# A change to a kernel

A Trainium2 kernel in Tile for eight cores. Each change is traced through the code before it is run; then its result is given, and at the end why.

## The inputs

From the reference program:

~~~python
kernel_name = 'mk_adaln_d1_jaxref_r4_47b42b'
~~~

The reference program's inputs, by name, type and shape, before any split over the cores:

~~~text
L0_attn_input_: bfloat16 [4, 512, 512]
L0_attn_in_proj_w: bfloat16 [3136, 512]
L0_attn_conv1d_weight: bfloat16 [2048, 1, 4]
L0_attn_conv1d_bias: bfloat16 [2048]
L0_attn_z_bias: bfloat16 [1024]
L0_attn_D: bfloat16 [64]
L0_attn_out_proj_w: bfloat16 [512, 1024]
L0_ffn_weight: bfloat16 [512, 512]
L0_ffn_bias: bfloat16 [512]
L0_c: bfloat16 [4, 512]
L0_wmod: bfloat16 [512, 3072]
~~~

## The kernel

This version passes the check below. Parts that the changes do not touch are left out, as marked.

~~~python
import numpy as np
import ml_dtypes
import concourse.bass as bass
import concourse.tile as tile
from concourse import mybir
from concourse.libnrt import ArmIdentity
from concourse.kernels.custom_comms.operand import get_peer_info
F32 = mybir.dt.float32
BF = mybir.dt.bfloat16
AF = mybir.ActivationFunctionType
OP = mybir.AluOpType
ET = mybir.EngineType
NARMS = 128
BIG = 1.0e30
def input_shard_spec():
    ab = ("core_a", "core_b")
    return {
        "L0_attn_input_": (ab, None, None),
        "L0_c": (ab, None),
    }
I32 = mybir.dt.int32
def _consts():
    bf = ml_dtypes.bfloat16
    i = np.arange(128)
    same = (i[:, None] // 64) == (i[None, :] // 64)
# ... lines 26 to 31 left out
    ohe = np.zeros((64, 4, 128), np.float32)
# ... lines 33 to 36 left out
    roh = np.zeros((16, 8, 64), np.float32)
    for r in range(16):
        roh[r, r % 8, :] = 1.0
    lc = np.zeros((68, 2, 64), np.float32)
    for k in range(64):
        lc[k, :, k + 1:] = 0.0
        for z in range(64):
            if z > k:
                lc[k, :, z] = -BIG
    for cp in range(2):
        for hl in range(2):
            lc[64 + cp * 2 + hl, cp, :] = -1.0
    return f32c, ohe.reshape(64, 512).astype(bf), roh.reshape(16, 512).astype(bf), lc.reshape(68, 128).astype(bf)
def kernel(tc, ins, outs):
    nc = tc.nc
    x_d = ins["L0_attn_input_"]
    w_d = ins["L0_attn_in_proj_w"]
    cw_d = ins["L0_attn_conv1d_weight"]
# ... lines 55 to 57 left out
    wo_d = ins["L0_attn_out_proj_w"]
    wf_d = ins["L0_ffn_weight"]
# ... lines 60 to 66 left out
    roh_d = nc.inline_tensor(roh_np)
    lc_d = nc.inline_tensor(lc_np)
    scr = nc.dram_tensor("s_scr", (64, 512), BF)
    par_s = nc.sync.partition_id() % 2
    par_g = nc.gpsimd.partition_id() % 2
    par_p = nc.tensor.partition_id() % 2
    ds = bass.ds
# ... lines 74 to 76 left out
    def peer(arm, r):
        base = arm.logical - arm.logical % 8
        return get_peer_info(arm.pa, by_logical[base + r].pa)
    from contextlib import ExitStack
    with ExitStack() as es:
        sb = es.enter_context(tc.sbuf_pool(name="sb", bufs=1))
        wk = es.enter_context(tc.sbuf_pool(name="wk", bufs=2))
        ek = es.enter_context(tc.sbuf_pool(name="ek", bufs=4))
        ps = es.enter_context(tc.psum_pool(name="ps", bufs=8))
        rg = sb.tile([128, 2, 4, 128], BF, name="rg")
        fin = sb.tile([128, 8, 2, 512], BF, name="fin")
        cc = es.enter_context(tc.collective(replica_groups=groups, shared_outs=[rg[:], fin[:]], sems=5))
        es.enter_context(tc.manual_schedule(engines={ET.PE, ET.Activation, ET.DVE, ET.SP, ET.Pool}))
        def pf(name):
            return ps.tile([128, 512], F32, name=name, tag="b")
        def pb(name):
            return ps.tile([128, 1024], BF, name=name, tag="b")
        V, A, G = nc.vector, nc.scalar, nc.gpsimd
        x = sb.tile([128, 4, 512], BF, name="x", tag="m_x")
        x_v = x_d[0].rearrange("(t p) d -> p t d", p=128)
        cT = sb.tile([128, 4], BF, name="cT")
        A.dma_start(out=cT[:], in_=c_d[0].rearrange("(k p) -> p k", p=128))
        nc.sync.dma_start(out=x[:, 0:2], in_=x_v[:, 0:2])
        nc.sync.dma_start(out=x[:, 2:4], in_=x_v[:, 2:4])
        wn = sb.tile([128, 12, 512], BF, name="wn", tag="m_wn")
        wdt = sb.tile([32, 512], BF, name="wdt")
        def wload(dst, base, blocks, step):
            nc.sync.dma_start(
                out=dst,
                in_=w_d[ds(base + par_s * step, blocks * 128), :].rearrange("(b p) d -> p b d", p=128),
            )
        wm1 = sb.tile([128, 4, 1024], BF, name="wm1", tag="m_w1")
        wm_v = wm_d.rearrange("(k p) e -> p k e", p=128)
        nc.sync.dma_start(out=wm1[:, 0:2], in_=wm_v[:, 0:2, 0:1024])
        nc.sync.dma_start(out=wm1[:, 2:4], in_=wm_v[:, 2:4, 0:1024])
        wload(wn[:, 0:4, :], 0, 4, 512)
        nc.sync.dma_start(out=wdt[:], in_=w_d[ds(3072 + par_s * 32, 32), :])
        f32c = sb.tile([128, 512], F32, name="f32c")
        nc.sync.dma_start(out=f32c[:], in_=f32c_d[:, :])
        tri = f32c[:, 0:128]
        striu = f32c[:, 128:256]
        wload(wn[:, 4:6, :], 1024, 2, 256)
        wload(wn[:, 6:8, :], 1536, 2, 256)
        wload(wn[:, 8:12, :], 2048, 4, 512)
        R = sb.tile([84, 16, 512], BF, name="R")
        L = sb.tile([84, 16, 128], BF, name="L")
        nc.sync.dma_start(out=R[68:84], in_=roh_d[:, :].unsqueeze(1).to_broadcast([16, 16, 512]))
        lc_t = sb.tile([68, 128], BF, name="lc")
        nc.sync.dma_start(out=lc_t[:], in_=lc_d[:, :])
        ohe_t = sb.tile([64, 4, 128], BF, name="ohe")
        nc.sync.dma_start(out=ohe_t[:].rearrange("p g m -> p (g m)"), in_=ohe_d[:, :])
        cw = sb.tile([128, 8, 4], BF, name="cw")
        cbt = sb.tile([128, 8], BF, name="cbt")
        zbt = sb.tile([128, 4], BF, name="zbt")
        ident = sb.tile([128, 128], BF, name="ident")
        G.memset(ident[:], 1.0)
        G.affine_select(out=ident[:], in_=ident[:], pattern=[[-1, 128]], compare_op=OP.is_equal,
                        fill=0.0, base=0, channel_multiplier=1)
# ... lines 135 to 141 left out
        G.dma_start(out=zbt[:], in_=zb_d[ds(par_g * 512, 512)].rearrange("(b p) -> p b", p=128))
        Db = sb.tile([128, 32], BF, name="Db")
        G.dma_start(out=Db[:], in_=D_d[ds(par_g * 32, 32)].partition_broadcast(128))
        fbt = sb.tile([128, 4], BF, name="fbt")
        G.dma_start(out=fbt[:], in_=fb_d[:].rearrange("(b p) -> p b", p=128))
        raw = sb.tile([128, 8, 515], BF, name="raw")
        G.memset(raw[:, :, 0:3], 0.0)
        dg = sb.tile([128, 32, 128], BF, name="dg")
        VCONV = (1, 3, 5)
        GCONV = ()
        for (o, n) in ((4, 1), (0, 1), (6, 2), (2, 1)):
            G.affine_select(
                out=dg[:, o * 4:(o + n) * 4, :],
                in_=cw[:, o:o + n, :].rearrange("p b k -> p (b k)").unsqueeze(2).to_broadcast([128, n * 4, 128]),
                pattern=[[0, n * 4], [-1, 128]], compare_op=OP.is_equal, fill=0.0, base=0,
                channel_multiplier=1,
            )
        cbf = sb.tile([128, 8], F32, name="cbf")
        G.tensor_copy(out=cbf[:], in_=cbt[:])
        cwf = sb.tile([128, 8, 4], F32, name="cwf")
        G.tensor_copy(out=cwf[:], in_=cw[:])
        half = sb.tile([128, 4], F32, name="half")
        G.memset(half[:], -0.5)
        zbf = sb.tile([128, 4], F32, name="zbf")
        G.tensor_copy(out=zbf[:], in_=zbt[:])
        Xp = sb.tile([128, 4, 16, 64], BF, name="Xp")
        G.memset(Xp[:], 0.0)
        wmg = sb.tile([128, 4, 1024], BF, name="wmg")
        nc.sync.dma_start(out=wmg[:, :, 0:512], in_=wm_v[:, :, 1024:1536])
        nc.sync.dma_start(out=wmg[:, :, 512:1024], in_=wm_v[:, :, 2560:3072])
        won = sb.tile([128, 2, 4, 512], BF, name="won")
        wo_v = wo_d.rearrange("(b p) e -> p b e", p=128)
        nc.sync.dma_start(out=won[:, 0], in_=wo_v[:, :, ds(par_s * 512, 512)])
        nc.sync.dma_start(out=won[:, 1], in_=wo_v[:, :, ds((1 - par_s) * 512, 512)])
        wfn = sb.tile([128, 4, 512], BF, name="wfn")
        nc.sync.dma_start(out=wfn[:], in_=wf_d.rearrange("(b p) e -> p b e", p=128))
        wmb = sb.tile([128, 4, 1024], BF, name="wmb")
        nc.sync.dma_start(out=wmb[:], in_=wm_v[:, :, 1536:2560])
        xm = sb.tile([128, 2, 512], BF, name="xm")
        for r in range(2):
            nc.sync.dma_start(out=xm[:, r, :], in_=x_d[0, ds(r * 256 + par_s * 128, 128), :])
        scT = sb.tile([128, 4], BF, name="scT")
        A.activation(out=scT[:], in_=cT[:], func=AF.Silu)
        def rsqrt(mv, n, nm):
            y = sb.tile([128, n], F32, name="ry" + nm)
            m = sb.tile([128, n], F32, name="rm" + nm)
            V.tensor_scalar(out=m[:], in0=mv[:, :, 0], scalar1=-1.0, scalar2=None, op0=OP.mult)
            G.tensor_scalar(out=y[:], in0=mv[:, :, 1], scalar1=1e-5, scalar2=None, op0=OP.add)
            G.tensor_tensor(out=y[:], in0=y[:], in1=half[:, 0:n], op=OP.pow)
            G.tensor_tensor(out=m[:], in0=m[:], in1=y[:], op=OP.mult)
            return y, m
        def rsqrt_v(mv, n, nm):
            v, y, t, q, m = (sb.tile([128, n], F32, name=f"r{i}{nm}") for i in range(5))
            g = sb.tile([128, n], I32, name="rg" + nm)
# ... lines 196 to 205 left out
        def warm(n):
            junk = pf("junk")
            for _ in range(n):
                nc.tensor.matmul(junk[:, 0:128], lhsT=ident[:], rhs=ident[:], start=True, stop=True)
        def rfill(a):
            V.tensor_copy(out=R[0:64, a:a + 8].rearrange("k a (h s) -> k (a h) s", s=64),
                          in_=ident[0:64, 0:64].unsqueeze(1).to_broadcast([64, 64, 64]))
        rfill(0)
        st1 = sb.tile([128, 4, 6], F32, name="st1")
        mv1 = sb.tile([128, 4, 2], F32, name="mv1")
# ... lines 216 to 220 left out
        xn = sb.tile([128, 4, 512], BF, name="xn", tag="m_xn")
        for t in (0, 1, 2):
            V.tensor_scalar(out=xn[:, t, :], in0=x[:, t, :], scalar1=mv1[:, t, 0:1], scalar2=rs1[:, t:t + 1],
                            op0=OP.subtract, op1=OP.mult)
        for t in (3,):
            A.activation(out=xn[:, t, :], in_=x[:, t, :], func=AF.Identity, scale=rs1[:, t:t + 1], bias=nm1[:, t:t + 1])
        rfill(8)
        def evac(eng, out, in_):
            if eng is A:
                A.copy(out=out, in_=in_)
            else:
                V.tensor_copy(out=out, in_=in_)
        WT = sb.tile([128, 4, 1536], BF, name="WT")
        wtd = sb.tile([128, 4, 32], BF, name="wtd")
        def wtrans(bp, eng):
            tps = pb("wtps")
            v = tps[:].rearrange("p (b k q) -> p b k q", b=2, k=4)
            for b2 in range(2):
                for k in range(4):
                    nc.tensor.transpose(v[:, b2, k, :], wn[:, bp * 2 + b2, k * 128:(k + 1) * 128], ident[:])
            evac(eng, WT[:, :, bp * 256:(bp + 1) * 256].rearrange("p k (b q) -> p b k q", b=2), v)
        def wdt_trans():
            tpd = pb("wtps")
            vd = tpd[:, 0:128].rearrange("p (k q) -> p k q", k=4)
            for k in range(4):
                nc.tensor.transpose(vd[:, k, :], wdt[:, k * 128:(k + 1) * 128], ident[0:32, 0:32])
            A.copy(out=wtd[:], in_=vd)
        mps = pf("mps")
        def mods1(ks):
            for k in ks:
                for j in range(8):
                    nc.tensor.matmul(mps[:, j:j + 1], lhsT=wm1[:, k, j * 128:(j + 1) * 128], rhs=scT[:, k:k + 1],
                                     start=(k == 0 and j == 0), stop=(k == 3), skip_group_check=True)
# ... lines 254 to 265 left out
        mod1 = sb.tile([128, 8], F32, name="mod1")
        V.tensor_copy(out=mod1[:, 0:4], in_=mps[:, 0:4])
        V.tensor_scalar(out=mod1[:, 4:8], in0=mps[:, 4:8], scalar1=1.0, scalar2=None, op0=OP.add)
        hT = sb.tile([128, 4, 512], BF, name="hT", tag="m_h")
        for k in range(4):
            for tp in range(2):
# ... lines 272 to 275 left out
                else:
                    V.tensor_scalar(out=o, in0=hv[tp][:, :, k, :], scalar1=mod1[:, 4 + k:5 + k],
                                    scalar2=mod1[:, k:k + 1], op0=OP.mult, op1=OP.add)
        wtrans(0, A)
        wdt_trans()
        wtrans(1, A)
        V.tensor_copy(out=L[0:68], in_=lc_t[:].unsqueeze(1).to_broadcast([68, 16, 128]))
        dt = sb.tile([128, 4, 32], F32, name="dt")
        dtf = dt[:].rearrange("p t h -> p (t h)")
        def dtcalc():
            dps = pf("dps")
            dpv = dps[:, 0:128].rearrange("p (t h) -> p t h", t=4)
            for t in range(4):
                for k in range(4):
                    nc.tensor.matmul(dpv[:, t, :], lhsT=hT[:, k, t * 128:(t + 1) * 128], rhs=wtd[:, k, :],
                                     start=(k == 0), stop=(k == 3))
            A.activation(out=dtf, in_=dps[:, 0:128], func=AF.Softplus)
        vacc = {}
        cv = sb.tile([128, 8, 512], BF, name="cv")
        zs = sb.tile([128, 4, 512], BF, name="zs")
        bs = cv[:, 4:6, :]
        cs = cv[:, 6:8, :]
        def proj(e):
            p1 = pf("p1")
            for k in range(4):
                nc.tensor.matmul(p1[:], lhsT=WT[:, k, e * 128:(e + 1) * 128], rhs=hT[:, k, :], start=(k == 0), stop=(k == 3))
            if e >= 8:
                A.activation(out=zs[:, e - 8, :], in_=p1[:], func=AF.Silu, bias=zbf[:, e - 8:e - 7])
            elif e in VCONV:
                acc = wk.tile([128, 512], F32, name="acc")
                A.activation(out=acc[:], in_=p1[:], func=AF.Identity, scale=cwf[:, e, 3:4], bias=cbf[:, e:e + 1])
                for d in (1, 2, 3):
                    V.scalar_tensor_tensor(out=acc[:, d:512], in0=p1[:, 0:512 - d], scalar=cwf[:, e, 3 - d:4 - d],
                                           in1=acc[:, d:512], op0=OP.mult, op1=OP.add)
                vacc[e] = acc
            else:
                A.copy(out=raw[:, e, 3:515], in_=p1[:])
                if e in GCONV:
                    acc = sb.tile([128, 512], F32, name=f"gacc{e}")
                    G.tensor_scalar(out=acc[:], in0=raw[:, e, 3:515], scalar1=cwf[:, e, 3:4], scalar2=cbf[:, e:e + 1],
                                    op0=OP.mult, op1=OP.add)
                    for k in range(3):
                        G.scalar_tensor_tensor(out=acc[:], in0=raw[:, e, k:k + 512], scalar=cwf[:, e, k:k + 1],
                                               in1=acc[:], op0=OP.mult, op1=OP.add)
                    vacc[e] = acc
        def conv(e):
            if e in vacc:
                A.activation(out=cv[:, e, :], in_=vacc[e][:], func=AF.Silu)
                return
            p2 = pf("p2")
            for k in range(4):
                nc.tensor.matmul(p2[:], lhsT=dg[:, e * 4 + k, :], rhs=raw[:, e, k:k + 512], start=(k == 0), stop=(k == 3))
            A.activation(out=cv[:, e, :], in_=p2[:], func=AF.Silu, bias=cbf[:, e:e + 1])
        dt2 = sb.tile([128, 4, 2, 8, 4], F32, name="dt2")
        ST = sb.tile([64, 512], BF, name="ST")
        dec = sb.tile([128, 2, 4, 2, 8], F32, name="dec")
        decs = sb.tile([128, 4, 32], F32, name="decs")
        rdt = sb.tile([128, 4, 32], F32, name="rdt")
        def dup():
            for a in range(2):
                V.tensor_copy(out=dt2[:, :, a], in_=dt[:].rearrange("p t (g h) -> p t h g", g=4))
        def cums():
            sps = pf("sps")
            for t in range(4):
                nc.tensor.matmul(sps[0:64, t * 128:(t + 1) * 128],
                                 lhsT=dt2[:, t].rearrange("p a h g -> p (a h g)"), rhs=tri, start=True, stop=True)
            V.tensor_copy(out=ST[:], in_=sps[0:64, :])
            V.tensor_tensor(out=ST[32:64, :], in0=sps[32:64, :], in1=ST[32:64, :], op=OP.subtract)
            nc.sync.dma_start(out=scr[:, :], in_=ST[:])
            nc.sync.dma_start(out=L[68:84].rearrange("p a z -> p (a z)"),
                              in_=scr[:, :].rearrange("(a g) t -> a (g t)", g=4))
            for hl in range(2):
                for cp in range(2):
                    row = 64 + cp * 2 + hl
                    nc.sync.dma_start(
                        out=R[row:row + 1, :, :].rearrange("o a (h s) -> o a h s", s=64),
                        in_=bass.AP(tensor=scr, offset=hl * 16384 + cp * 64, ap=[[16384, 1], [128, 16], [2048, 8], [1, 64]]))
        tps_ = []
        def totals():
            tp_ = pf("tot")
            tps_.append(tp_)
            tv = tp_[:, 0:256].rearrange("p (c n) -> p c n", c=2)
            for cp in range(2):
                nc.tensor.matmul(tv[:, cp, :], lhsT=f32c[:, 256 + cp * 128:384 + cp * 128], rhs=dtf, start=True, stop=True)
            nc.tensor.matmul(tp_[:, 256:384], lhsT=striu, rhs=dtf, start=True, stop=True)
            for g2 in range(2):
                for cp in range(2):
                    src = tv[g2 * 64:(g2 + 1) * 64, cp, :].rearrange("p (t a b h) -> p t a b h", t=4, a=2, b=2)
                    A.activation(out=dec[g2 * 64:(g2 + 1) * 64, cp], in_=src[:, :, :, g2, :], func=AF.Exp, scale=-1.0)
            A.activation(out=decs[:].rearrange("p t h -> p (t h)"), in_=tp_[:, 256:384], func=AF.Exp, scale=-1.0)
        def recip():
            V.reciprocal(out=rdt[:], in_=dt[:])
            V.tensor_tensor(out=rdt[:], in0=rdt[:], in1=Db[:].unsqueeze(1).to_broadcast([128, 4, 32]), op=OP.mult)
        EX = sb.tile([128, 3, 4, 512], BF, name="EX", tag="m_wn")
        E = EX[:, 0]
        Xs = EX[:, 1]
        Xd = EX[:, 2]
        Bt = sb.tile([128, 4, 256], BF, name="Bt")
        def xb(t):
            xp = pb("xp")
            for j in range(6):
                nc.tensor.transpose(xp[:, j * 128:(j + 1) * 128], cv[:, j, t * 128:(t + 1) * 128], ident[:])
            xv = xp[:, 0:512].rearrange("p (h q) -> p h q", q=16)
            xq = xp[:, 0:512].rearrange("p (h a q) -> p h a q", a=2, q=16)
            pq = Xp[:, t].rearrange("p h (b q) -> p h b q", q=16)
            A.copy(out=pq[:, :, 0:4:3, :], in_=xq)
            A.copy(out=Bt[:, t, :], in_=xp[:, 512:768])
            V.tensor_tensor(out=Xs[:, t, :].rearrange("p (h q) -> p h q", q=16), in0=xv,
                            in1=decs[:, t, :].unsqueeze(2).to_broadcast([128, 32, 16]), op=OP.mult)
        def xd(t):
            pq = Xp[:, t].rearrange("p h (b q) -> p h b q", q=16)
            G.tensor_tensor(out=Xd[:, t, :].rearrange("p (h a q) -> p h a q", a=2, q=16), in0=pq[:, :, 0:4:3, :],
                            in1=rdt[:, t, :].rearrange("p (h a) -> p h a", a=2).unsqueeze(3).to_broadcast([128, 16, 2, 16]),
                            op=OP.mult)
        Gs = sb.tile([128, 4, 4, 64], BF, name="Gs")
        def gmat():
# ... lines 392 to 401 left out
            for g2 in range(2):
                A.copy(out=Gs[:].rearrange("p t (a b) s -> p t a b s", b=2)[:, :, :, g2, :],
                       in_=gp[g2][:].rearrange("p (t a s) -> p t a s", t=4, a=2))
        def expand():
            for g in range(4):
                ep = pf("ep")
                nc.tensor.matmul(ep[:], lhsT=ohe_t[:, g, :], rhs=ST[:], start=True, stop=True)
                A.activation(out=E[:, g, :], in_=ep[:], func=AF.Exp)
        mod2 = sb.tile([128, 8], F32, name="mod2")
        gfb = sb.tile([128, 4], BF, name="gfb")
        am = sb.tile([128, 4], F32, name="am")
        agb = sb.tile([128, 4], F32, name="agb")
        sg = sb.tile([128, 4, 512], BF, name="sg", tag="m_xn")
        bw = sb.tile([128, 4, 512], BF, name="bw", tag="m_x")
        WoT = sb.tile([128, 8, 512], BF, name="WoT", tag="m_w1")
        bwT = sb.tile([128, 4, 512], BF, name="bwT")
        gate = sb.tile([128, 8], F32, name="gate")
        sgn = sb.tile([128, 8], F32, name="sgn")
        def modsg():
# ... lines 421 to 428 left out
            G.tensor_tensor(out=gate[:], in0=gate[:], in1=sgn[:], op=OP.mult)
            G.tensor_scalar(out=gate[:], in0=gate[:], scalar1=0.25, scalar2=None, op0=OP.max)
            G.tensor_tensor(out=gate[:], in0=gate[:], in1=sgn[:], op=OP.mult)
            G.tensor_tensor(out=gfb[:], in0=gate[:, 4:8], in1=fbt[:], op=OP.mult)
        def modsb():
            mb = pf("mb")
            for k in range(4):
                for j in range(8):
                    nc.tensor.matmul(mb[:, j:j + 1], lhsT=wmb[:, k, j * 128:(j + 1) * 128], rhs=scT[:, k:k + 1],
                                     start=(k == 0 and j == 0), stop=(k == 3), skip_group_check=True)
            V.tensor_copy(out=mod2[:, 0:4], in_=mb[:, 0:4])
            V.tensor_scalar(out=mod2[:, 4:8], in0=mb[:, 4:8], scalar1=1.0, scalar2=None, op0=OP.add)
        def wscale():
            for b in range(4):
                V.tensor_scalar(out=won[:, :, b, :], in0=won[:, :, b, :], scalar1=gate[:, b:b + 1], scalar2=None, op0=OP.mult)
        def absmean():
            for b in range(4):
                V.tensor_reduce(out=am[:, b:b + 1], in_=wfn[:, b, :], axis=mybir.AxisListType.X,
                                op=OP.add, apply_absolute_value=True)
        def bscale():
            G.tensor_tensor(out=agb[:], in0=am[:], in1=gate[:, 4:8], op=OP.mult)
            G.tensor_scalar(out=agb[:], in0=agb[:], scalar1=1.0 / 256.0, scalar2=None, op0=OP.mult)
            V.tensor_scalar(out=sg[:], in0=wfn[:], scalar1=0.0, scalar2=0.5, op0=OP.is_ge, op1=OP.subtract)
            for b in range(4):
                V.tensor_scalar(out=bw[:, b, :], in0=sg[:, b, :], scalar1=agb[:, b:b + 1], scalar2=None, op0=OP.mult)
        def wo_trans(i, eng):
            tps = pb("wtps")
            v = tps[:].rearrange("p (j q) -> p j q", j=2)
            for j2 in range(2):
                j = i * 2 + j2
                for b in range(4):
                    nc.tensor.transpose(v[:, j2, b * 128:(b + 1) * 128],
                                        won[:, j // 4, b, (j % 4) * 128:(j % 4 + 1) * 128], ident[:])
            evac(eng, WoT[:, i * 2:i * 2 + 2, :], v)
        def bw_trans(i, eng):
            tps = pb("wtps")
            v = tps[:].rearrange("p (j q) -> p j q", j=2)
            for j2 in range(2):
                for b in range(4):
                    nc.tensor.transpose(v[:, j2, b * 128:(b + 1) * 128],
                                        bw[:, b, (i * 2 + j2) * 128:(i * 2 + j2 + 1) * 128], ident[:])
            evac(eng, bwT[:, i * 2:i * 2 + 2, :], v)
        gt = sb.tile([128, 4, 4, 128], BF, name="gt", tag="m_h")
        oc = sb.tile([128, 2, 512], BF, name="oc")
        S = [sb.tile([128, 2, 128], BF, name=f"S{c}") for c in range(8)]
        G.memset(S[0][:], 0.0)
        Ms = {}
        def delta(t):
            M = wk.tile([128, 4, 8, 64], BF, name="M")
            Ms[t] = M
            for g in range(4):
                dl = pf("dl")
                nc.tensor.matmul(dl[:], lhsT=L[:, g * 4 + t, :], rhs=R[:, g * 4 + t, :], start=True, stop=True)
                eL = ek.tile([128, 8, 64], BF, name="eL")
                A.activation(out=eL[:].rearrange("p h s -> p (h s)"), in_=dl[:], func=AF.Exp)
                V.tensor_tensor(out=M[:, g], in0=eL[:],
                                in1=Gs[:, t, g, :].unsqueeze(1).to_broadcast([128, 8, 64]), op=OP.mult)
        def states(t):
            for cp in range(2):
                c = 2 * t + cp
                if c < 7:
                    sp = pf("sp")
                    spv = sp[:, 0:256].rearrange("p (a q) -> p a q", a=2)
                    for g in range(4):
                        g2, a = g % 2, g // 2
                        nc.tensor.matmul(spv[g2 * 64:(g2 + 1) * 64, a, :],
                                         lhsT=Bt[cp * 64:(cp + 1) * 64, t, g * 64:(g + 1) * 64],
                                         rhs=Xs[cp * 64:(cp + 1) * 64, t, g * 128:(g + 1) * 128],
                                         start=True, stop=True)
                    tm = wk.tile([128, 2, 128], F32, name="tm")
                    eng = V if c < 3 else G
                    add = spv
                    if eng is G:
                        se = sb.tile([128, 2, 128], F32, name=f"se{c}")
                        A.copy(out=se[:], in_=spv)
                        add = se[:]
                    eng.tensor_tensor(
                        out=tm[:].rearrange("p a (h q) -> p (a h) q", q=16),
                        in0=S[c][:].rearrange("p a (h q) -> p (a h) q", q=16),
                        in1=dec[:, cp, t].rearrange("p a h -> p (a h)").unsqueeze(2).to_broadcast([128, 16, 16]),
                        op=OP.mult)
                    eng.tensor_tensor(out=S[c + 1][:], in0=tm[:], in1=add, op=OP.add)
        def outs_(t):
            M = Ms[t]
            yd = [pf("yd") for _ in range(2)]
            for cp in range(2):
                for g in range(4):
                    nc.tensor.matmul(yd[cp][:, g * 64:(g + 1) * 64], lhsT=Xd[:, t, g * 128:(g + 1) * 128],
                                     rhs=ident[:, cp * 64:(cp + 1) * 64], start=(g == 0), stop=False, skip_group_check=True)
            for g in range(4):
                for a in range(2):
                    for j in range(4):
                        h = g * 8 + j * 2 + a
                        for cp in range(2):
                            nc.tensor.matmul(
                                yd[cp][32 * j:32 * j + 32, g * 64:(g + 1) * 64],
                                lhsT=Xp[cp * 64:(cp + 1) * 64, t, h // 2, a * 32:a * 32 + 32],
                                rhs=M[cp * 64:(cp + 1) * 64, g, j * 2 + a, :],
                                start=False, stop=(g == 3 and a == 1), skip_group_check=True)
            yo = [pf("yo") for _ in range(2)]
            for cp in range(2):
                c = 2 * t + cp
                tk = slice(c * 64, c * 64 + 64)
                for g in range(4):
                    g2, a = g % 2, g // 2
                    o = (cp * 2 + a) * 64
                    nc.tensor.matmul(yo[g2][:, o:o + 64], lhsT=S[c][g2 * 64:(g2 + 1) * 64, a, :],
                                     rhs=cs[g2 * 64:(g2 + 1) * 64, a, tk], start=True, stop=True)
            t1 = wk.tile([128, 4, 2, 64], F32, name="t1")
            t2 = wk.tile([128, 4, 128], BF, name="t2")
            for g2 in range(2):
                V.tensor_tensor(
                    out=t1[:].rearrange("p (a b) c s -> p a b c s", b=2)[:, :, g2],
                    in0=yo[g2][:, 0:256].rearrange("p (c a s) -> p a c s", c=2, a=2),
                    in1=E[:, g2::2, t * 128:(t + 1) * 128].rearrange("p a (c s) -> p a c s", c=2),
                    op=OP.mult)
            for cp in range(2):
                V.tensor_tensor(out=t2[:, :, cp * 64:(cp + 1) * 64], in0=t1[:, :, cp, :],
                                in1=yd[cp][:, 0:256].rearrange("p (g s) -> p g s", g=4), op=OP.add)
            V.tensor_tensor(out=gt[:, t], in0=t2[:], in1=zs[:, :, t * 128:(t + 1) * 128], op=OP.mult)
        def exchange(r):
            for arm in tc.SwitchCoreId([ET.Pool], n=NARMS):
                me = arm.logical % 8
                p = peer(arm, me ^ 1)
                cc.remote_dma(rg[:, r], gt[:, 2 * r + 1 - me % 2], remote_sem=cc.sems[r],
                              pid=p.peer_pid, routing_id=p.peer_routing_id, dma_engine_mask=p.peer_dma_mask)
            cc.wait_inc(cc.sems[r], 16, acquire=[rg[:, r]])
        ops = {}
        def outproj(r, part):
            if part == 0:
                ops[r] = pf("op")
                nc.tensor.matmul(ops[r][:], lhsT=ident[:], rhs=xm[:, r, :], start=True, stop=False, skip_group_check=True)
                for j in range(4):
                    nc.tensor.matmul(ops[r][:], lhsT=gt[:, ds(par_p + 2 * r, 1), j, :].rearrange("p a q -> p (a q)"),
                                     rhs=WoT[:, j, :], start=False, stop=False, skip_group_check=True)
            else:
                for j in range(4):
                    nc.tensor.matmul(ops[r][:], lhsT=rg[:, r, j, :], rhs=WoT[:, 4 + j, :], start=False, stop=True,
                                     skip_group_check=True)
        tl = {}
        def stats(r):
            op = ops[r]
            st = sb.tile([128, 6], F32, name=f"st2{r}")
            mv = sb.tile([128, 2], F32, name=f"mv2{r}")
# ... lines 573 to 576 left out
        def normT(r):
            op = ops[r]
            mv, rs, nm = tl[r]
            x2 = wk.tile([128, 512], BF, name="x2")
# ... lines 581 to 585 left out
            h2 = wk.tile([128, 4, 128], BF, name="h2")
# ... lines 587 to 621 left out
        proj(0)
        dtcalc()
        dup()
        proj(1)
        proj(2)
        totals()
        cums()
        wtrans(2, V)
        proj(3)
        wtrans(3, V)
        proj(4)
        conv(1)
        proj(5)
        conv(4)
        recip()
        proj(6)
        modsg()
        conv(0)
        proj(7)
        conv(3)
        conv(6)
        wtrans(4, V)
        conv(7)
        conv(5)
        wtrans(5, V)
        gmat()
        proj(8)
        wscale()
        conv(2)
        xb(0)
        proj(9)
        xb(1)
        wo_trans(0, V)
        proj(10)
        xb(2)
        xb(3)
        proj(11)
        absmean()
        delta(0)
        bscale()
        states(0)
        states(1)
        expand()
        xd(0)
        xd(1)
        states(2)
        states(3)
        wo_trans(1, V)
        delta(1)
        xd(2)
        xd(3)
        wo_trans(2, V)
        outs_(0)
        bw_trans(0, V)
        delta(2)
        outs_(1)
        exchange(0)
        wo_trans(3, V)
        modsb()
        delta(3)
        bw_trans(1, V)
        outs_(2)
        outproj(0, 0)
        outs_(3)
        exchange(1)
        outproj(0, 1)
# ... lines 688 to 703 left out
~~~

## The check

Each version is built for the chip and then run in the instruction-level simulator with its race detector on. The run must end, and the outputs must be finite and agree with the reference within bounds. A version can fail by a data race, a semaphore race, a deadlock, NaN or inf, wrong values, a read of memory that it has not written, or a refusal by the build. The simulator fills memory that was never written with NaN and refuses most reads of bytes that still belong to an earlier tile. Tile gives a tile its slot at its first write; tiles of one tag take their slots in the order in which the code first writes them, while other ready work may be reordered; a deadlock over slots is found when the kernel is built. The race detector takes semaphore waits and drains, with what follows from them, as order. Queue order serves between TensorE's matmuls and transposes, except in the row-tile case below; on another engine it does not order a compute instruction's write after an earlier compute instruction's read, whatever the distance. It also counts as data races, when nothing orders them, two engines on one PSUM bank and 32-partition quadrant, reads included; two matmuls from different row tiles of one tiling mode into one bank and quadrant; and two Pool instructions in which different Q7 cores both read or both write the same 16 partitions, the cores being counted from each operand's start partition. A wait on an engine's compute instruction covers its earlier compute instructions. Most reads of SBUF or PSUM bytes last written under another tensor's name are refused, padding included.

## Change 1, to the kernel above

~~~diff
--- before.py
+++ after.py
@@ -46,7 +46,8 @@
     for cp in range(2):
         for hl in range(2):
             lc[64 + cp * 2 + hl, cp, :] = -1.0
-    return f32c, ohe.reshape(64, 512).astype(bf), roh.reshape(16, 512).astype(bf), lc.reshape(68, 128).astype(bf)
+    roh = np.repeat(roh[:, :, None, :], 16, axis=2)
+    return f32c, ohe.reshape(64, 512).astype(bf), roh.reshape(16, 8192).astype(bf), lc.reshape(68, 128).astype(bf)
 def kernel(tc, ins, outs):
     nc = tc.nc
     x_d = ins["L0_attn_input_"]
@@ -81,7 +82,8 @@
     with ExitStack() as es:
         sb = es.enter_context(tc.sbuf_pool(name="sb", bufs=1))
         wk = es.enter_context(tc.sbuf_pool(name="wk", bufs=2))
-        ek = es.enter_context(tc.sbuf_pool(name="ek", bufs=4))
+        ek = es.enter_context(tc.sbuf_pool(name="ek", bufs=3))
+        el = es.enter_context(tc.sbuf_pool(name="el", bufs=8))
         ps = es.enter_context(tc.psum_pool(name="ps", bufs=8))
         rg = sb.tile([128, 2, 4, 128], BF, name="rg")
         fin = sb.tile([128, 8, 2, 512], BF, name="fin")
@@ -109,8 +111,9 @@
         wm_v = wm_d.rearrange("(k p) e -> p k e", p=128)
         nc.sync.dma_start(out=wm1[:, 0:2], in_=wm_v[:, 0:2, 0:1024])
         nc.sync.dma_start(out=wm1[:, 2:4], in_=wm_v[:, 2:4, 0:1024])
-        wload(wn[:, 0:4, :], 0, 4, 512)
+        wload(wn[:, 0:2, :], 0, 2, 512)
         nc.sync.dma_start(out=wdt[:], in_=w_d[ds(3072 + par_s * 32, 32), :])
+        wload(wn[:, 2:4, :], 256, 2, 512)
         f32c = sb.tile([128, 512], F32, name="f32c")
         nc.sync.dma_start(out=f32c[:], in_=f32c_d[:, :])
         tri = f32c[:, 0:128]
@@ -118,9 +121,9 @@
         wload(wn[:, 4:6, :], 1024, 2, 256)
         wload(wn[:, 6:8, :], 1536, 2, 256)
         wload(wn[:, 8:12, :], 2048, 4, 512)
-        R = sb.tile([84, 16, 512], BF, name="R")
+        R = sb.tile([84, 8, 16, 64], BF, name="R")
         L = sb.tile([84, 16, 128], BF, name="L")
-        nc.sync.dma_start(out=R[68:84], in_=roh_d[:, :].unsqueeze(1).to_broadcast([16, 16, 512]))
+        nc.sync.dma_start(out=R[68:84].rearrange("p h a s -> p (h a s)"), in_=roh_d[:, :])
         lc_t = sb.tile([68, 128], BF, name="lc")
         nc.sync.dma_start(out=lc_t[:], in_=lc_d[:, :])
         ohe_t = sb.tile([64, 4, 128], BF, name="ohe")
@@ -144,12 +147,12 @@
         G.dma_start(out=Db[:], in_=D_d[ds(par_g * 32, 32)].partition_broadcast(128))
         fbt = sb.tile([128, 4], BF, name="fbt")
         G.dma_start(out=fbt[:], in_=fb_d[:].rearrange("(b p) -> p b", p=128))
-        raw = sb.tile([128, 8, 515], BF, name="raw")
+        raw = sb.tile([128, 8, 515], BF, name="raw", tag="m_raw")
         G.memset(raw[:, :, 0:3], 0.0)
         dg = sb.tile([128, 32, 128], BF, name="dg")
-        VCONV = (1, 3, 5)
+        VCONV = (0, 2, 4)
         GCONV = ()
-        for (o, n) in ((4, 1), (0, 1), (6, 2), (2, 1)):
+        for (o, n) in ((1, 1), (3, 1), (5, 3)):
             G.affine_select(
                 out=dg[:, o * 4:(o + n) * 4, :],
                 in_=cw[:, o:o + n, :].rearrange("p b k -> p (b k)").unsqueeze(2).to_broadcast([128, n * 4, 128]),
@@ -167,19 +170,19 @@
         Xp = sb.tile([128, 4, 16, 64], BF, name="Xp")
         G.memset(Xp[:], 0.0)
         wmg = sb.tile([128, 4, 1024], BF, name="wmg")
+        won = sb.tile([128, 2, 4, 512], BF, name="won")
+        wo_v = wo_d.rearrange("(b p) e -> p b e", p=128)
+        wfn = sb.tile([128, 4, 512], BF, name="wfn")
+        xm = sb.tile([128, 2, 512], BF, name="xm")
         nc.sync.dma_start(out=wmg[:, :, 0:512], in_=wm_v[:, :, 1024:1536])
         nc.sync.dma_start(out=wmg[:, :, 512:1024], in_=wm_v[:, :, 2560:3072])
-        won = sb.tile([128, 2, 4, 512], BF, name="won")
-        wo_v = wo_d.rearrange("(b p) e -> p b e", p=128)
-        nc.sync.dma_start(out=won[:, 0], in_=wo_v[:, :, ds(par_s * 512, 512)])
-        nc.sync.dma_start(out=won[:, 1], in_=wo_v[:, :, ds((1 - par_s) * 512, 512)])
-        wfn = sb.tile([128, 4, 512], BF, name="wfn")
-        nc.sync.dma_start(out=wfn[:], in_=wf_d.rearrange("(b p) e -> p b e", p=128))
-        wmb = sb.tile([128, 4, 1024], BF, name="wmb")
-        nc.sync.dma_start(out=wmb[:], in_=wm_v[:, :, 1536:2560])
-        xm = sb.tile([128, 2, 512], BF, name="xm")
-        for r in range(2):
-            nc.sync.dma_start(out=xm[:, r, :], in_=x_d[0, ds(r * 256 + par_s * 128, 128), :])
+        def late1():
+            nc.sync.dma_start(out=won[:, 0], in_=wo_v[:, :, ds(par_s * 512, 512)])
+        def late2():
+            nc.sync.dma_start(out=wfn[:], in_=wf_d.rearrange("(b p) e -> p b e", p=128))
+            nc.sync.dma_start(out=won[:, 1], in_=wo_v[:, :, ds((1 - par_s) * 512, 512)])
+            for r in range(2):
+                nc.sync.dma_start(out=xm[:, r, :], in_=x_d[0, ds(r * 256 + par_s * 128, 128), :])
         scT = sb.tile([128, 4], BF, name="scT")
         A.activation(out=scT[:], in_=cT[:], func=AF.Silu)
         def rsqrt(mv, n, nm):
@@ -208,7 +211,7 @@
             for _ in range(n):
                 nc.tensor.matmul(junk[:, 0:128], lhsT=ident[:], rhs=ident[:], start=True, stop=True)
         def rfill(a):
-            V.tensor_copy(out=R[0:64, a:a + 8].rearrange("k a (h s) -> k (a h) s", s=64),
+            V.tensor_copy(out=R[0:64, a:a + 4].rearrange("k h a s -> k (h a) s"),
                           in_=ident[0:64, 0:64].unsqueeze(1).to_broadcast([64, 64, 64]))
         rfill(0)
         st1 = sb.tile([128, 4, 6], F32, name="st1")
@@ -224,7 +227,7 @@
                             op0=OP.subtract, op1=OP.mult)
         for t in (3,):
             A.activation(out=xn[:, t, :], in_=x[:, t, :], func=AF.Identity, scale=rs1[:, t:t + 1], bias=nm1[:, t:t + 1])
-        rfill(8)
+        rfill(4)
         def evac(eng, out, in_):
             if eng is A:
                 A.copy(out=out, in_=in_)
@@ -238,6 +241,8 @@
             for b2 in range(2):
                 for k in range(4):
                     nc.tensor.transpose(v[:, b2, k, :], wn[:, bp * 2 + b2, k * 128:(k + 1) * 128], ident[:])
+            if eng is None:
+                return v
             evac(eng, WT[:, :, bp * 256:(bp + 1) * 256].rearrange("p k (b q) -> p b k q", b=2), v)
         def wdt_trans():
             tpd = pb("wtps")
@@ -278,7 +283,7 @@
                                     scalar2=mod1[:, k:k + 1], op0=OP.mult, op1=OP.add)
         wtrans(0, A)
         wdt_trans()
-        wtrans(1, A)
+        wtrans(1, V)
         V.tensor_copy(out=L[0:68], in_=lc_t[:].unsqueeze(1).to_broadcast([68, 16, 128]))
         dt = sb.tile([128, 4, 32], F32, name="dt")
         dtf = dt[:].rearrange("p t h -> p (t h)")
@@ -295,37 +300,35 @@
         zs = sb.tile([128, 4, 512], BF, name="zs")
         bs = cv[:, 4:6, :]
         cs = cv[:, 6:8, :]
+        pj = {}
         def proj(e):
-            p1 = pf("p1")
+            pj[e] = p1 = pf("p1")
             for k in range(4):
                 nc.tensor.matmul(p1[:], lhsT=WT[:, k, e * 128:(e + 1) * 128], rhs=hT[:, k, :], start=(k == 0), stop=(k == 3))
+        def take(e):
+            p1 = pj[e]
             if e >= 8:
                 A.activation(out=zs[:, e - 8, :], in_=p1[:], func=AF.Silu, bias=zbf[:, e - 8:e - 7])
             elif e in VCONV:
-                acc = wk.tile([128, 512], F32, name="acc")
+                acc = ek.tile([128, 512], F32, name="acc")
                 A.activation(out=acc[:], in_=p1[:], func=AF.Identity, scale=cwf[:, e, 3:4], bias=cbf[:, e:e + 1])
-                for d in (1, 2, 3):
-                    V.scalar_tensor_tensor(out=acc[:, d:512], in0=p1[:, 0:512 - d], scalar=cwf[:, e, 3 - d:4 - d],
-                                           in1=acc[:, d:512], op0=OP.mult, op1=OP.add)
                 vacc[e] = acc
             else:
                 A.copy(out=raw[:, e, 3:515], in_=p1[:])
-                if e in GCONV:
-                    acc = sb.tile([128, 512], F32, name=f"gacc{e}")
-                    G.tensor_scalar(out=acc[:], in0=raw[:, e, 3:515], scalar1=cwf[:, e, 3:4], scalar2=cbf[:, e:e + 1],
-                                    op0=OP.mult, op1=OP.add)
-                    for k in range(3):
-                        G.scalar_tensor_tensor(out=acc[:], in0=raw[:, e, k:k + 512], scalar=cwf[:, e, k:k + 1],
-                                               in1=acc[:], op0=OP.mult, op1=OP.add)
-                    vacc[e] = acc
+        def vconv(e):
+            acc = vacc[e]
+            for d in (1, 2, 3):
+                V.scalar_tensor_tensor(out=acc[:, d:512], in0=pj[e][:, 0:512 - d], scalar=cwf[:, e, 3 - d:4 - d],
+                                       in1=acc[:, d:512], op0=OP.mult, op1=OP.add)
         def conv(e):
+            pj[e] = p2 = pf("p2")
+            for k in range(4):
+                nc.tensor.matmul(p2[:], lhsT=dg[:, e * 4 + k, :], rhs=raw[:, e, k:k + 512], start=(k == 0), stop=(k == 3))
+        def silu(e):
             if e in vacc:
                 A.activation(out=cv[:, e, :], in_=vacc[e][:], func=AF.Silu)
-                return
-            p2 = pf("p2")
-            for k in range(4):
-                nc.tensor.matmul(p2[:], lhsT=dg[:, e * 4 + k, :], rhs=raw[:, e, k:k + 512], start=(k == 0), stop=(k == 3))
-            A.activation(out=cv[:, e, :], in_=p2[:], func=AF.Silu, bias=cbf[:, e:e + 1])
+            else:
+                A.activation(out=cv[:, e, :], in_=pj[e][:], func=AF.Silu, bias=cbf[:, e:e + 1])
         dt2 = sb.tile([128, 4, 2, 8, 4], F32, name="dt2")
         ST = sb.tile([64, 512], BF, name="ST")
         dec = sb.tile([128, 2, 4, 2, 8], F32, name="dec")
@@ -342,14 +345,13 @@
             V.tensor_copy(out=ST[:], in_=sps[0:64, :])
             V.tensor_tensor(out=ST[32:64, :], in0=sps[32:64, :], in1=ST[32:64, :], op=OP.subtract)
             nc.sync.dma_start(out=scr[:, :], in_=ST[:])
+            late1()
             nc.sync.dma_start(out=L[68:84].rearrange("p a z -> p (a z)"),
                               in_=scr[:, :].rearrange("(a g) t -> a (g t)", g=4))
-            for hl in range(2):
-                for cp in range(2):
-                    row = 64 + cp * 2 + hl
-                    nc.sync.dma_start(
-                        out=R[row:row + 1, :, :].rearrange("o a (h s) -> o a h s", s=64),
-                        in_=bass.AP(tensor=scr, offset=hl * 16384 + cp * 64, ap=[[16384, 1], [128, 16], [2048, 8], [1, 64]]))
+            for cp in range(2):
+                nc.sync.dma_start(
+                    out=R[64 + cp * 2:66 + cp * 2].rearrange("o h a s -> o (h a) s"),
+                    in_=bass.AP(tensor=scr, offset=cp * 64, ap=[[16384, 2], [128, 128], [1, 64]]))
         tps_ = []
         def totals():
             tp_ = pf("tot")
@@ -371,17 +373,17 @@
         Xs = EX[:, 1]
         Xd = EX[:, 2]
         Bt = sb.tile([128, 4, 256], BF, name="Bt")
-        def xb(t):
+        def xb(t, eb=None):
             xp = pb("xp")
             for j in range(6):
                 nc.tensor.transpose(xp[:, j * 128:(j + 1) * 128], cv[:, j, t * 128:(t + 1) * 128], ident[:])
             xv = xp[:, 0:512].rearrange("p (h q) -> p h q", q=16)
             xq = xp[:, 0:512].rearrange("p (h a q) -> p h a q", a=2, q=16)
             pq = Xp[:, t].rearrange("p h (b q) -> p h b q", q=16)
-            A.copy(out=pq[:, :, 0:4:3, :], in_=xq)
-            A.copy(out=Bt[:, t, :], in_=xp[:, 512:768])
             V.tensor_tensor(out=Xs[:, t, :].rearrange("p (h q) -> p h q", q=16), in0=xv,
                             in1=decs[:, t, :].unsqueeze(2).to_broadcast([128, 32, 16]), op=OP.mult)
+            A.copy(out=Bt[:, t, :], in_=xp[:, 512:768])
+            A.copy(out=pq[:, :, 0:4:3, :], in_=xq)
         def xd(t):
             pq = Xp[:, t].rearrange("p h (b q) -> p h b q", q=16)
             G.tensor_tensor(out=Xd[:, t, :].rearrange("p (h a q) -> p h a q", a=2, q=16), in0=pq[:, :, 0:4:3, :],
@@ -430,7 +432,13 @@
             G.tensor_scalar(out=gate[:], in0=gate[:], scalar1=0.25, scalar2=None, op0=OP.max)
             G.tensor_tensor(out=gate[:], in0=gate[:], in1=sgn[:], op=OP.mult)
             G.tensor_tensor(out=gfb[:], in0=gate[:, 4:8], in1=fbt[:], op=OP.mult)
+        wm_ = []
+        def late3():
+            wmb = sb.tile([128, 4, 1024], BF, name="wmb", tag="m_raw")
+            nc.sync.dma_start(out=wmb[:], in_=wm_v[:, :, 1536:2560])
+            wm_.append(wmb)
         def modsb():
+            wmb = wm_[0]
             mb = pf("mb")
             for k in range(4):
                 for j in range(8):
@@ -442,9 +450,9 @@
             for b in range(4):
                 V.tensor_scalar(out=won[:, :, b, :], in0=won[:, :, b, :], scalar1=gate[:, b:b + 1], scalar2=None, op0=OP.mult)
         def absmean():
+            junk = sb.tile([128, 512], BF, name="ajunk")
             for b in range(4):
-                V.tensor_reduce(out=am[:, b:b + 1], in_=wfn[:, b, :], axis=mybir.AxisListType.X,
-                                op=OP.add, apply_absolute_value=True)
+                A.activation(out=junk[:], in_=wfn[:, b, :], func=AF.Abs, accum_out=am[:, b:b + 1])
         def bscale():
             G.tensor_tensor(out=agb[:], in0=am[:], in1=gate[:, 4:8], op=OP.mult)
             G.tensor_scalar(out=agb[:], in0=agb[:], scalar1=1.0 / 256.0, scalar2=None, op0=OP.mult)
@@ -473,43 +481,56 @@
         S = [sb.tile([128, 2, 128], BF, name=f"S{c}") for c in range(8)]
         G.memset(S[0][:], 0.0)
         Ms = {}
+        NV = 3
+        eLs = {}
         def delta(t):
+            for g in range(4):
+                dl = pf("dl")
+                nc.tensor.matmul(dl[:], lhsT=L[:, g * 4 + t, :], rhs=R[:, :, g * 4 + t, :], start=True, stop=True)
+                eL = eLs[t, g] = el.tile([128, 8, 64], BF, name="eL")
+                A.activation(out=eL[:].rearrange("p h s -> p (h s)"), in_=dl[:], func=AF.Exp)
+        def mmul(t):
             M = wk.tile([128, 4, 8, 64], BF, name="M")
             Ms[t] = M
             for g in range(4):
-                dl = pf("dl")
-                nc.tensor.matmul(dl[:], lhsT=L[:, g * 4 + t, :], rhs=R[:, g * 4 + t, :], start=True, stop=True)
-                eL = ek.tile([128, 8, 64], BF, name="eL")
-                A.activation(out=eL[:].rearrange("p h s -> p (h s)"), in_=dl[:], func=AF.Exp)
-                V.tensor_tensor(out=M[:, g], in0=eL[:],
+                V.tensor_tensor(out=M[:, g], in0=eLs[t, g][:],
                                 in1=Gs[:, t, g, :].unsqueeze(1).to_broadcast([128, 8, 64]), op=OP.mult)
-        def states(t):
+        sps_ = {}
+        def states(c):
+            t, cp = c // 2, c % 2
+            sp = pf("sp")
+            spv = sps_[c] = sp[:, 0:256].rearrange("p (a q) -> p a q", a=2)
+            for g in range(4):
+                g2, a = g % 2, g // 2
+                nc.tensor.matmul(spv[g2 * 64:(g2 + 1) * 64, a, :],
+                                 lhsT=Bt[cp * 64:(cp + 1) * 64, t, g * 64:(g + 1) * 64],
+                                 rhs=Xs[cp * 64:(cp + 1) * 64, t, g * 128:(g + 1) * 128],
+                                 start=True, stop=True)
+            if c >= NV:
+                se = sb.tile([128, 2, 128], F32, name=f"se{c}")
+                A.copy(out=se[:], in_=spv)
+                sps_[c] = se[:]
+        def chain(c):
+            t, cp = c // 2, c % 2
+            tm = wk.tile([128, 2, 128], F32, name="tm")
+            eng = V if c < NV else G
+            eng.tensor_tensor(
+                out=tm[:].rearrange("p a (h q) -> p (a h) q", q=16),
+                in0=S[c][:].rearrange("p a (h q) -> p (a h) q", q=16),
+                in1=dec[:, cp, t].rearrange("p a h -> p (a h)").unsqueeze(2).to_broadcast([128, 16, 16]),
+                op=OP.mult)
+            eng.tensor_tensor(out=S[c + 1][:], in0=tm[:], in1=sps_[c], op=OP.add)
+        def outs_(t):
+            M = Ms[t]
+            yo = [pf("yo") for _ in range(2)]
             for cp in range(2):
                 c = 2 * t + cp
-                if c < 7:
-                    sp = pf("sp")
-                    spv = sp[:, 0:256].rearrange("p (a q) -> p a q", a=2)
-                    for g in range(4):
-                        g2, a = g % 2, g // 2
-                        nc.tensor.matmul(spv[g2 * 64:(g2 + 1) * 64, a, :],
-                                         lhsT=Bt[cp * 64:(cp + 1) * 64, t, g * 64:(g + 1) * 64],
-                                         rhs=Xs[cp * 64:(cp + 1) * 64, t, g * 128:(g + 1) * 128],
-                                         start=True, stop=True)
-                    tm = wk.tile([128, 2, 128], F32, name="tm")
-                    eng = V if c < 3 else G
-                    add = spv
-                    if eng is G:
-                        se = sb.tile([128, 2, 128], F32, name=f"se{c}")
-                        A.copy(out=se[:], in_=spv)
-                        add = se[:]
-                    eng.tensor_tensor(
-                        out=tm[:].rearrange("p a (h q) -> p (a h) q", q=16),
-                        in0=S[c][:].rearrange("p a (h q) -> p (a h) q", q=16),
-                        in1=dec[:, cp, t].rearrange("p a h -> p (a h)").unsqueeze(2).to_broadcast([128, 16, 16]),
-                        op=OP.mult)
-                    eng.tensor_tensor(out=S[c + 1][:], in0=tm[:], in1=add, op=OP.add)
-        def outs_(t):
-            M = Ms[t]
+                tk = slice(c * 64, c * 64 + 64)
+                for g in range(4):
+                    g2, a = g % 2, g // 2
+                    o = (cp * 2 + a) * 64
+                    nc.tensor.matmul(yo[g2][:, o:o + 64], lhsT=S[c][g2 * 64:(g2 + 1) * 64, a, :],
+                                     rhs=cs[g2 * 64:(g2 + 1) * 64, a, tk], start=True, stop=True)
             yd = [pf("yd") for _ in range(2)]
             for cp in range(2):
                 for g in range(4):
@@ -525,15 +546,6 @@
                                 lhsT=Xp[cp * 64:(cp + 1) * 64, t, h // 2, a * 32:a * 32 + 32],
                                 rhs=M[cp * 64:(cp + 1) * 64, g, j * 2 + a, :],
                                 start=False, stop=(g == 3 and a == 1), skip_group_check=True)
-            yo = [pf("yo") for _ in range(2)]
-            for cp in range(2):
-                c = 2 * t + cp
-                tk = slice(c * 64, c * 64 + 64)
-                for g in range(4):
-                    g2, a = g % 2, g // 2
-                    o = (cp * 2 + a) * 64
-                    nc.tensor.matmul(yo[g2][:, o:o + 64], lhsT=S[c][g2 * 64:(g2 + 1) * 64, a, :],
-                                     rhs=cs[g2 * 64:(g2 + 1) * 64, a, tk], start=True, stop=True)
             t1 = wk.tile([128, 4, 2, 64], F32, name="t1")
             t2 = wk.tile([128, 4, 128], BF, name="t2")
             for g2 in range(2):
@@ -619,68 +631,104 @@
                     p = peer(arm, 0)
                     cc.remote_dma(fin[:, me, r, c0:c1], oc[:, r, c0:c1], remote_sem=cc.sems[n],
                                   pid=p.peer_pid, routing_id=p.peer_routing_id, dma_engine_mask=p.peer_dma_mask)
-        proj(0)
         dtcalc()
         dup()
+        proj(0)
+        take(0)
         proj(1)
+        totals()
+        vconv(0)
+        cums()
+        take(1)
+        late2()
         proj(2)
-        totals()
-        cums()
+        take(2)
         wtrans(2, V)
+        vconv(2)
         proj(3)
+        take(3)
         wtrans(3, V)
         proj(4)
-        conv(1)
+        take(4)
+        vconv(4)
         proj(5)
-        conv(4)
+        take(5)
+        expand()
         recip()
         proj(6)
+        take(6)
         modsg()
-        conv(0)
         proj(7)
+        take(7)
+        wscale()
+        delta(0)
+        conv(1)
         conv(3)
+        silu(0)
+        silu(2)
+        silu(4)
+        wo_trans(0, V)
+        conv(5)
+        silu(1)
+        wtrans(4, V)
         conv(6)
-        wtrans(4, V)
+        silu(3)
         conv(7)
-        conv(5)
+        late3()
+        silu(5)
         wtrans(5, V)
+        silu(6)
+        wo_trans(1, V)
+        silu(7)
+        xb(0)
+        proj(8)
+        take(8)
         gmat()
-        proj(8)
-        wscale()
-        conv(2)
-        xb(0)
+        xd(0)
+        xb(1)
+        states(0)
+        chain(0)
+        mmul(0)
         proj(9)
-        xb(1)
-        wo_trans(0, V)
+        take(9)
+        states(1)
+        chain(1)
+        xb(2)
+        xd(1)
         proj(10)
-        xb(2)
+        take(10)
         xb(3)
         proj(11)
+        take(11)
         absmean()
-        delta(0)
+        states(2)
+        chain(2)
+        outs_(0)
+        delta(1)
+        states(3)
+        states(4)
+        states(5)
+        states(6)
+        chain(3)
+        xd(2)
+        chain(4)
+        chain(5)
+        mmul(1)
+        delta(2)
+        wo_trans(2, V)
+        chain(6)
+        xd(3)
         bscale()
-        states(0)
-        states(1)
-        expand()
-        xd(0)
-        xd(1)
-        states(2)
-        states(3)
-        wo_trans(1, V)
-        delta(1)
-        xd(2)
-        xd(3)
-        wo_trans(2, V)
-        outs_(0)
+        outs_(1)
+        mmul(2)
+        delta(3)
         bw_trans(0, V)
-        delta(2)
-        outs_(1)
+        wo_trans(3, V)
+        outs_(2)
+        mmul(3)
         exchange(0)
-        wo_trans(3, V)
         modsb()
-        delta(3)
-        bw_trans(1, V)
-        outs_(2)
+        bw_trans(1, A)
         outproj(0, 0)
         outs_(3)
         exchange(1)
~~~

### Trace

1. The hunks in order.
 - `_consts`: `roh` is repeated to [16, 8, 16, 64] and returned as (16, 8192).
 - Pools: `ek` goes from 4 to 3 buffers, and a new `el` has 8.
 - `wload(wn[:, 0:4])` is split in two around the `wdt` load.
 - `R` becomes [84, 8, 16, 64], and its constant rows 68-83 are loaded flat.
 - `raw` gets tag `m_raw`. `VCONV` becomes (0, 2, 4), and the `dg` loop covers 1, 3, 5-7.
 - Loads of `won`, `wfn`, `xm` move into `late1`/`late2`; `wmb` moves into `late3` under `m_raw`.
 - `rfill` indexes the head axis of `R`; `wtrans` accepts `eng is None`; `wtrans(1)` evacuates on VectorE.
 - `proj`, `conv`, `delta` and `states` are split into `take`, `vconv`, `silu`, `mmul` and `chain`.
 - `cums` loads R rows 64-67 with two DMAs. `xb` reorders its copies. `absmean` goes to ScalarE with `accum_out`.
 - `outs_` issues `yo` before `yd`.
 - The call list is reordered; `expand()` moves from after `states(1)` to after `take(5)`.

2. `roh` and `R` constants. Does the flat load give the old values? Old: row r, every a, (h s) with ones at h = r % 8. New: `roh[:, :, None, :]` repeated 16 times is [r, h, a, s], and `R[68:84].rearrange("p h a s -> p (h a s)")` has 8·16·64 = 8192 elements in that order. The matmul reads `R[:, :, g * 4 + t, :]`, which is [84, 8, 64], 512 columns with (h, s) order as before. Same values.

3. R rows 64-67. Old offset: hl·16384 + cp·64 + a·128 + h·2048. New AP: `offset=cp * 64, ap=[[16384, 2], [128, 128], [1, 64]]`; the middle index is h·16 + a, hence h·2048 + a·128. Rows 64 + 2cp + hl match. `rfill(0)` and `rfill(4)` cover h 0-3 and 4-7, each 4·16 = 64 blocks of 64. The shapes agree with `to_broadcast([64, 64, 64])`.

4. `wload` split: base 0 with 2 blocks and base 256 with 2 blocks, each at step 512. Rows 0-255 and 256-511 of the core's part land in blocks 0-1 and 2-3, as before.

5. `VCONV` and `dg`. Convolution on TensorE is now for e = 1, 3, 5, 6, 7; the loop `((1, 1), (3, 1), (5, 3))` writes dg blocks 4-7, 12-15 and 20-31, all those read. `take` copies `raw` for the same five, and the memset writes columns 0-2. Nothing unwritten is read there.

6. Space per partition. Added: `ek` acc 3·2048 = 6144, `el` 8·1024 = 8192, `ajunk` 1024, in all 15360. Removed: old `ek` 4·1024 = 4096, `wk` acc 2·2048 = 4096, separate `wmb` 8192, in all 16384. The sum falls by about 1 KiB, so no new pressure.

7. Tag `m_raw`. Is `wmb` written while `raw` still has readers in later code? The last reader is `conv(7)`, and the call list has `conv(7)` then `late3()`. `modsb` reads `wm_[0]` later still. That order lets the slot pass.

8. The same question for tag `m_wn`, because `expand` moved. The sb pool has `bufs=1`. `wn = sb.tile([128, 12, 512], BF, name="wn", tag="m_wn")` and `EX = sb.tile([128, 3, 4, 512], BF, name="EX", tag="m_wn")`; neither line is in the diff. `E = EX[:, 0]`, and `expand` does `A.activation(out=E[:, g, :], in_=ep[:], func=AF.Exp)`. Both tiles are 12288 bytes on one slot.
 In the old list the last wn reader, `wtrans(5, V)`, precedes `xb(0)`, which first writes EX through Xs, and `expand` comes after that. In the new list `expand()` follows `take(5)` and precedes `wtrans(4, V)` and `wtrans(5, V)`.
 `wtrans(4)` transposes `wn[:, 8]` and `wn[:, 9]`, and `wtrans(5)` `wn[:, 10]` and `wn[:, 11]`. So the first write of EX is E at g = 0, while wn still has sixteen transposes to come.

9. Can those transposes run while the E write waits? The kernel fixes the schedule with `tc.manual_schedule(engines={ET.PE, ET.Activation, ET.DVE, ET.SP, ET.Pool})`, so Activation stands at the first Exp of `expand`. Everything later on it waits: `take(6)`, `take(7)`, the eL Exps, the silus.
 On TensorE, before `wtrans(4)`, come four `ep`, `proj(6)`, whatever `modsg` issues (left out), `proj(7)`, four `dl` of `delta(0)`, then conv(1), conv(3), `wo_trans(0)` and conv(5).
 The PSUM tag `b` has 8 slots. Even with every earlier tile gone, ep takes 4, p1 for 6 and 7 take 2, and dl 0 and 1 take 2, which makes 8; modsg can only add. All eight have their readers on Activation behind the blocked write. The third `dl` gets no slot.
 The `wtps` of `wtrans(4)` is first written later under the same tag, so it cannot take a slot ahead of the third `dl`. The wait closes: the E write waits for wn to be released; that release waits for the transposes of wtrans(4) and wtrans(5); those wait for PSUM slots; and the slots wait for Activation.

10. Would VectorE or an earlier tile break the ring? The VectorE work that frees earlier p1 tiles (`vconv(4)` comes before `expand`) is already counted as gone. No instruction other than the sixteen transposes ends wn's life. The ring stays.

11. Remaining places, briefly. `eLs` holds 8 tiles: `delta(1)` makes eight and `mmul(0)` is already issued, so `delta(2)` has slots after `mmul(1)`. `acc` has three buffers for e = 0, 2, 4. `states` runs for c = 0..6 and `chain` for 0..6, with chain c ≥ 3 on Pool reading `se`, which is SBUF and therefore legal where Pool cannot touch PSUM (the Trainium skill, PSUM page). The VectorE `chain` for c < 3 has one PSUM input. `absmean` runs before `bscale`, so `am` is written before it is read.

12. Weighing. Step 8's early first write of EX on wn's slot is met on the fixed order, and step 9 shows that no slot frees it. The other changes traced here close. The forecast is a slot deadlock, most likely found when the kernel is built.

Verdict before the run: it deadlocks (chance of passing: 4 in 100).

### Result

The version deadlocked.

~~~text
concourse.bass_interp.DeadlockException: Deadlock detected!
Tile EX_371 (needed by I-510, InstActivation from kernel.py::411) is waiting for a slot of tag 'm_wn' of pool 'sb' (bufs=1); all of that tag's slots are held by wn_131.
Tile dl_586 (needed by I-587, InstMatmult from kernel.py::489) is waiting for a slot of tag 'b' of pool 'ps' (bufs=8); all of that tag's slots are held by dl_578, dl_582, ep_508, ep_511, ep_514, ep_517, p1_522, p1_568.
Tile wmb_644 (needed by I-645, InstDMACopy from kernel.py::438) is waiting for a slot of tag 'm_raw' of pool 'sb' (bufs=1); all of that tag's slots are held by raw_168.
If the tiles on a line above must be live at the same time, raise bufs= for their tag or give some of them another tag.
Core 0, ins I-513, InstActivation from kernel.py::411 deadlocked waiting for instruction I-510, InstActivation from kernel.py::411 to start in instruction I-513
Core 0, ins I-516, InstActivation from kernel.py::411 deadlocked waiting for instruction I-513, InstActivation from kernel.py::411 to start in instruction I-516
Core 0, ins I-527, InstTensorCopy from kernel.py::317 deadlocked waiting for instruction I-519, InstActivation from kernel.py::411 to start in instruction I-527
Core 0, ins I-573, InstTensorCopy from kernel.py::317 deadlocked waiting for instruction I-527, InstTensorCopy from kernel.py::317 to start in instruction I-573
Core 0, ins I-581, InstActivation from kernel.py::491 deadlocked waiting for instruction I-573, InstTensorCopy from kernel.py::317 to start in instruction I-581
Core 0, ins I-585, InstActivation from kernel.py::491 deadlocked waiting for instruction I-581, InstActivation from kernel.py::491 to start in instruction I-585
Core 0, ins I-589, InstActivation from kernel.py::491 deadlocked waiting for instruction I-587, InstMatmult from kernel.py::489 to complete in instruction I-589
[cut]
~~~

## Trying a fix

Steps 8 and 9 found this: EX_371 is the tile that I-510, the first Exp of `expand`, needs, and wn_131 holds `m_wn`. The holders of tag `b` match: four ep, p1_522 and p1_568, dl_578 and dl_582; dl_586 waits. wmb_644 waits for raw_168 as a consequence. The listing is cut.

~~~diff
--- before.py
+++ after.py
@@ -654,5 +654,4 @@
         proj(5)
         take(5)
-        expand()
         recip()
         proj(6)
@@ -678,4 +677,5 @@
         silu(5)
         wtrans(5, V)
+        expand()
         silu(6)
         wo_trans(1, V)
~~~

The first write of EX now follows the last transposes of wn on the fixed order, and still precedes `outs_(0)`, which reads E. No space is added. At the new place only the p2 tiles of `conv(6)` and `conv(7)` remain open in tag `b`, so four ep fit in its 8 slots. `late3` then finds raw released by `conv(7)`. The remaining risk is a second fault in the reordered tail, which never ran; the counts for `el`, `acc` and M close. Chance of passing: 88 in 100.

The patched version passed the check.

The run confirms that the reordered list fits its slots once `expand()` follows `wtrans(5, V)`; nothing was run on a chip. The count of open tiles at the new place assumes that those of `modsg` are released by then; part of `modsg` is left out, so the pass, and not the printed code, bears this out. The patch cures the fault for the check. It gives up the place of `expand()` right after `take(5)`, though the call still comes earlier than before the change, ahead of `xb(0)`. E is a slice of `EX`; giving it a tile of its own under a tag apart from `m_wn` would be another place to mend.

## Why change 1 failed

The rule is in the check's text: a tile takes its slot at its first write, so it waits while other tiles hold all of the tag's slots. Before the change, `xb(0)` made the first write of `EX`, through Xs. It came after `wtrans(5, V)`, the last reader of `wn`, and `expand()` came later still.

On a chip. The build stops while the instructions are being ordered, so no program exists and nothing reaches a chip.

The trace in hindsight. The forecast was right. Steps 8 and 9 decided it: the early first write of `EX`, sixteen transposes of `wn` still to come, and the count 4 + 2 + 2 = 8. Step 9 puts all eight readers behind the blocked write, while the reader of the first `ep` is that write itself. Step 9 leaned on `modsg`, which is left out, only to say that it could add tiles; the holders show none of its tiles there. Step 7's pass of `m_raw` in list order holds: the patched version keeps that tag sharing and passed. It also passed with the pools of step 6 and the tile counts of step 11 as they were.

To carry over. When a call is moved earlier in a manually scheduled list, find whether it makes the first write of a tile whose tag has all its slots held at that point, and check that the remaining uses of the tile whose slot it needs do not depend, through engine order, data or the slots of another tag, on that write or on work that the waiting engine does after it.
